# Finer key loads with a bounded number in flight, and the softmax round trip interleaved between load parts on the sync queue

A Trainium2 kernel in raw Bass, reviewed for correctness before it was run.

## The reference

~~~python
import numpy as np
import jax
import jax.numpy as jnp
def _softmax(x, axis=-1):
    return jax.nn.softmax(x, axis=axis)
def _gelu(x):
    return jax.nn.gelu(x, approximate=True)
def _silu(x):
    return jax.nn.silu(x)
def _sigmoid(x):
    return jax.nn.sigmoid(x)
def _layernorm(x, axis=-1, eps=1e-05):
    m = jnp.mean(x, axis=axis, keepdims=True)
    v = jnp.var(x, axis=axis, keepdims=True)
    return (x - m) / jnp.sqrt(v + eps)
def _scatter_add(tgt, idx, src, axis=0):
    return tgt.at[idx].add(src)
def _segment_sum(src, seg, n):
    return jax.ops.segment_sum(src, seg, n)
kernel_name = 'mk_rec_standalone_d1_rec_r8_ef249e'
def setup_inputs(seed: int=0):
    np.random.seed(seed)
    _w = jnp.asarray
    def _rec_inputs():
        import jax
        import jax.numpy as jnp
        _rk = jax.random.key(seed)
        r_q = -9.80646e-05 + 1.00041 * jax.random.normal(jax.random.fold_in(_rk, 1), (2048, 128), jnp.float32)
        r_k = -9.97791e-05 + 0.999858 * jax.random.normal(jax.random.fold_in(_rk, 2), (2048, 200, 128), jnp.float32)
        r_mask = jax.random.randint(jax.random.fold_in(_rk, 3), (2048, 200), 0, 2, jnp.int32)
        return (r_q, r_k, r_mask)
    r_q, r_k, r_mask = _rec_inputs()
    def _L0_rec_setup():
        import jax, jax.numpy as jnp
        import numpy as np
        B, L, D, H = (512, 200, 128, 64)
        NEG = -1000000000.0
        key = jax.random.key(seed)
        ks = jax.random.split(key, 6)
        q = jax.random.normal(ks[0], (B, D), dtype=jnp.float32)
        k = jax.random.normal(ks[1], (B, L, D), dtype=jnp.float32)
        mask = jax.random.randint(ks[2], (B, L), 0, 2, dtype=jnp.int32)
        W1 = jax.random.normal(ks[3], (4 * D, H), dtype=jnp.float32) * (1.0 / np.sqrt(4 * D))
        b1 = jnp.zeros((H,), dtype=jnp.float32)
        alpha = jnp.full((1,), 0.25, dtype=jnp.float32)
        W2 = jax.random.normal(ks[4], (H, 1), dtype=jnp.float32) * (1.0 / np.sqrt(H))
        b2 = jnp.zeros((1,), dtype=jnp.float32)
        return {'q': q, 'k': k, 'mask': mask, 'W1': W1, 'b1': b1, 'alpha': alpha, 'W2': W2, 'b2': b2}
    _L0_rec_all = _L0_rec_setup()
    _L0_rec_in = {k: v for k, v in _L0_rec_all.items() if k in ('W1', 'b1', 'alpha', 'W2', 'b2')}
    del _L0_rec_all
    return {'r_q': r_q, 'r_k': r_k, 'r_mask': r_mask, 'L0_rec_W1': _L0_rec_in['W1'], 'L0_rec_b1': _L0_rec_in['b1'], 'L0_rec_alpha': _L0_rec_in['alpha'], 'L0_rec_W2': _L0_rec_in['W2'], 'L0_rec_b2': _L0_rec_in['b2']}
def reference(r_q, r_k, r_mask, L0_rec_W1, L0_rec_b1, L0_rec_alpha, L0_rec_W2, L0_rec_b2):
    import jax
    import jax.numpy as jnp
    def _L0_rec_ref(q, k, mask, W1, b1, alpha, W2, b2):
        import jax, jax.numpy as jnp
        import numpy as np
        B, L, D, H = (512, 200, 128, 64)
        NEG = -1000000000.0
        qe = jnp.broadcast_to(q[:, None, :], k.shape)
        feat = jnp.concatenate([qe, k, qe - k, qe * k], axis=-1)
        h = feat @ W1 + b1
        h = jnp.where(h >= 0, h, alpha[0] * h)
        a = (h @ W2 + b2)[..., 0]
        a = jnp.where(mask == 0, jnp.float32(NEG), a)
        w = jax.nn.softmax(a, axis=-1)
        return jnp.einsum('bl,bld->bd', w, k)
    y = _L0_rec_ref(r_q, r_k, r_mask, L0_rec_W1, L0_rec_b1, L0_rec_alpha, L0_rec_W2, L0_rec_b2)
    return y
_drawn_inputs = setup_inputs
def setup_inputs(seed=0):
    import zlib
    import numpy as np
    out = dict(_drawn_inputs(seed))
    spreads = {'L0_rec_b1': (0.0, 0.275)}
    factors = {}
    for name, (base, spread) in spreads.items():
        noise = np.random.default_rng([zlib.crc32(name.encode()), seed]).standard_normal(out[name].shape)
        drawn = base * np.exp(spread * noise) if base else spread * noise
        out[name] = jnp.asarray(drawn.astype(out[name].dtype))
    for name, factor in factors.items():
        out[name] = (out[name] * factor).astype(out[name].dtype)
    return out
~~~

## The kernel before

This version passed the check below.

~~~python
from contextlib import ExitStack
import concourse.bass as bass
from concourse import mybir
F32 = mybir.dt.float32
I32 = mybir.dt.int32
ALU = mybir.AluOpType
ACT = mybir.ActivationFunctionType
AX_X = mybir.AxisListType.X
P = 128
B, L, D, H = 2048, 200, 128, 64
SUB = 16
KP = P // SUB
J = L // KP
TILES = B // SUB
GT = 4
GROUPS = TILES // GT
SLOTS = 10
LAG = 6
AHEAD = SLOTS - LAG - 1
STEPS = TILES + LAG + 2
QUADS = 4
QP = P // QUADS
HALF_Q = QP // 2
BQ = SUB // QUADS
CD = D // QP
HALVES = 2
PAIRS = 4
TBUF = 3
CUTS = [0, 6, 12, 18, J]
PIECES = len(CUTS) - 1
HEAD_J = 12
HSETS = 3
NEG = -1000000000.0
def ge(eng, sem, value):
    if value > 0:
        eng.wait_ge(sem, value)
def attention_pooling(nc, r_q, r_k, r_mask, W1, b1, alpha, W2, b2, out):
    k_tiles = r_k.rearrange("(n b) (i j) d -> n (b i) (j d)", b=SUB, i=KP)
    mask_rows = r_mask.rearrange("(g s c w) l -> g c s w l", s=GT, c=QUADS, w=BQ)
    out_rows = out.rearrange("(g s c w) d -> g c s w d", s=GT, c=QUADS, w=BQ)
    q_rows = r_q.rearrange("(t y a w) d -> a y t (w d)", y=QP, a=QUADS, w=BQ)
    w1_rows = W1.rearrange("(f x) h -> x f h", x=QP)
    probs_dram = nc.dram_tensor("probs_scratch", [2, P, L], F32, kind="Internal").ap()
    probs_tiles = probs_dram.rearrange("x (c h s w) (i j) -> x h s c (w i) j", c=QUADS, h=2, s=GT, i=KP)[:, 0]
    with ExitStack() as ctx:
        def sb(name, shape, dt=F32):
            return ctx.enter_context(nc.sbuf_tensor(name, shape, dt))
        def ps(name, shape):
            return ctx.enter_context(nc.psum_tensor(name, shape, F32))
        def sem(name):
            return ctx.enter_context(nc.semaphore(name))
        keys = sb("keys", [P, SLOTS, J * D])
        keysT = sb("keysT", [P, TBUF, J * P])
        weff = sb("weff", [P, 2, BQ, CD, H])
        act = sb("act", [P, HALVES, QUADS, L])
        masks = sb("masks", [P, 2, L], I32)
        logits = sb("logits", [P, L])
        expd = sb("expd", [P, 2, L])
        probs_k = sb("probs_k", [P, 2, GT, J])
        pool_w = sb("pool_w", [P, 2, J, SUB])
        parts = sb("parts", [P, GT, D])
        pooled = sb("pooled", [P, 2, D])
        neg_max = sb("neg_max", [P, 1])
        exp_sum = sb("exp_sum", [P, 2])
        inv_sum = sb("inv_sum", [P, 2])
        own_b = sb("own_b", [P, SUB])
        quad_b = sb("quad_b", [P, SUB])
        place = sb("place", [P, GT, P])
        neg = sb("neg", [P, L])
        nshift = sb("nshift", [P, GROUPS])
        qX = sb("qX", [P, TILES, BQ, CD])
        wq = sb("wq", [P, CD, H])
        wk = sb("wk", [P, CD, H])
        al = sb("al", [P, 1])
        al1 = sb("al1", [P, 1])
        sgn2 = sb("sgn2", [P, 1])
        sgn = sb("sgn", [P, 1])
        wp = sb("wp", [P, CD, H])
        b1s = sb("b1s", [P, 1])
        b1c = sb("b1c", [P, 1])
        b2c = sb("b2c", [P, 1])
        w2c = sb("w2c", [P, 1])
        w2win = sb("w2win", [P, 2 * HALF_Q - 2])
        biast = sb("biast", [P, TILES, HALVES, QUADS])
        hP = ps("hP", [P, 6, 512])
        scoreP = ps("scoreP", [P, 512])
        poolP = ps("poolP", [P, 512])
        keys_in = [sem(f"keys_in{x}") for x in range(SLOTS)]
        mask_in = [sem(f"mask_in{x}") for x in range(2)]
        q_in = sem("q_in")
        w1_in = sem("w1_in")
        params_in = sem("params_in")
        consts_base = sem("consts_base")
        consts_done = sem("consts_done")
        zeroed = sem("zeroed")
        fold = sem("fold")
        qx_done = sem("qx_done")
        bias_mm = sem("bias_mm")
        bias_done = sem("bias_done")
        shift_mm = sem("shift_mm")
        keysT_done = sem("keysT_done")
        weffq_done = sem("weffq_done")
        weff_done = sem("weff_done")
        main_done = sem("main_done")
        t_done = sem("t_done")
        act_done = sem("act_done")
        score_done = sem("score_done")
        logits_ready = sem("logits_ready")
        scores_read = sem("scores_read")
        max_done = sem("max_done")
        exp_done = sem("exp_done")
        inv_done = sem("inv_done")
        probs_out = sem("probs_out")
        probs_in = [sem(f"probs_in{x}") for x in range(2 * GT)]
        poolw_done = sem("poolw_done")
        part_done = sem("part_done")
        parts_done = sem("parts_done")
        pooled_done = sem("pooled_done")
        pooled_moved = sem("pooled_moved")
        out_done = [sem(f"out_done{x}") for x in range(2)]
        w1 = act[:].rearrange("p k a l -> p (k a l)")[:, 0:4 * CD * H].rearrange("p (f c h) -> p f c h", f=4, c=CD)
        bias = keysT[:, 2, 0:TILES * HALVES * QUADS].rearrange("p (n k a) -> p n k a", k=HALVES, a=QUADS)
        q_sb = keys[:, SLOTS - 1, 0:B // P * D]
        block = ctx.enter_context(nc.Block())
        @block.sync
        def _(sp):
            def load_keys(n):
                for x in range(PIECES):
                    at = slice(CUTS[x] * D, CUTS[x + 1] * D)
                    sp.dma_start(keys[:, n % SLOTS, at], k_tiles[n][:, at]).then_inc(keys_in[n % SLOTS], 16)
            def load_mask(g):
                for c in range(QUADS):
                    sp.dma_start(masks[QP * c:QP * c + HALF_Q, g % 2, :],
                                 mask_rows[g, c]).then_inc(mask_in[g % 2], 16)
            sp.dma_start(al[:], alpha.rearrange("(a b) -> a b", b=1).broadcast_to([P, 1])).then_inc(params_in, 16)
            sp.dma_start(b2c[:], b2.rearrange("(a b) -> a b", b=1).broadcast_to([P, 1])).then_inc(params_in, 16)
            for r in range(2):
                sp.dma_start(b1c[H * r:H * r + H, :], b1.rearrange("(a b) -> a b", b=1)).then_inc(params_in, 16)
                sp.dma_start(w2c[H * r:H * r + H, :], W2).then_inc(params_in, 16)
            for a in range(QUADS):
                sp.dma_start(q_sb[QP * a:QP * a + QP, :].rearrange("y (t e) -> y t e", e=BQ * D),
                             q_rows[a]).then_inc(q_in, 16)
            for a in range(QUADS):
                sp.dma_start(w1[QP * a:QP * a + QP].rearrange("x f c h -> x (f c) h"),
                             w1_rows).then_inc(w1_in, 16)
            load_keys(0)
            for n in range(1, SLOTS):
                if n == 3:
                    sp.wait_ge(zeroed, 1)
                    load_mask(0)
                    load_mask(1)
                if n == SLOTS - 1:
                    sp.wait_ge(qx_done, 1)
                load_keys(n)
            for n in range(STEPS):
                if SLOTS <= n + AHEAD < TILES:
                    sp.wait_ge(part_done, n + AHEAD - SLOTS + 1)
                    load_keys(n + AHEAD)
                g = n // GT - 1
                if n % GT == 1 and 0 <= g < GROUPS - 2:
                    sp.wait_ge(scores_read, g + 1)
                    load_mask(g + 2)
                if n % GT == 0 and 0 <= g < GROUPS:
                    sp.wait_ge(exp_done, g + 1)
                    ge(sp, poolw_done, (g - 1) * GT)
                    sp.dma_start(probs_dram[g % 2], expd[:, g % 2, :]).then_inc(probs_out, 16)
                    sp.wait_ge(probs_out, (g + 1) * 16)
                    for t in range(GT):
                        sp.dma_start(probs_k[:, g % 2, t, :], probs_tiles[g % 2, t]
                                     ).then_inc(probs_in[GT * (g % 2) + t], 16)
                m = n - 1 - LAG
                if m % GT == GT - 1 and 0 <= m < TILES:
                    g = m // GT
                    sp.wait_ge(pooled_moved, g + 1)
                    for c in range(QUADS):
                        sp.dma_start(out_rows[g, c], pooled[QP * c:QP * c + HALF_Q, g % 2, :]
                                     ).then_inc(out_done[g % 2], 16)
            for x in range(2):
                sp.wait_ge(out_done[x], 16 * QUADS * (GROUPS // 2))
        @block.gpsimd
        def _(pool):
            g_ = nc.gpsimd
            def weights(n):
                ge(pool, weff_done, n)
                ge(pool, main_done, PAIRS * (n - 1))
                g_.tensor_tensor(weff[:, n % 2, :, :, :], qX[:, n, :, :].unsqueeze(3).broadcast_to([P, BQ, CD, H]),
                                 wp[:].unsqueeze(1).broadcast_to([P, BQ, CD, H]), ALU.mult
                                 ).then_inc(weffq_done, 1)
                pool.wait_ge(weffq_done, n + 1)
                g_.tensor_tensor(weff[:, n % 2, :, :, :], weff[:, n % 2, :, :, :],
                                 wk[:].unsqueeze(1).broadcast_to([P, BQ, CD, H]), ALU.add
                                 ).then_inc(weff_done, 1)
            g_.memset(own_b[:], 1.0).then_inc(consts_base, 1)
            g_.memset(quad_b[:], 0.0).then_inc(consts_base, 1)
            g_.memset(place[:], 0.0).then_inc(consts_base, 1)
            pool.wait_ge(fold, 7)
            pool.wait_ge(qx_done, 1)
            weights(0)
            pool.wait_ge(consts_base, 3)
            g_.affine_select(out=own_b[:], in_=own_b[:], compare_op=ALU.is_ge, fill=0.0, base=0,
                             pattern=[[-KP, SUB]], channel_multiplier=1).then_inc(consts_base, 1)
            pool.wait_ge(consts_base, 4)
            g_.affine_select(out=own_b[:], in_=own_b[:], compare_op=ALU.is_ge, fill=0.0, base=KP - 1,
                             pattern=[[KP, SUB]], channel_multiplier=-1).then_inc(consts_base, 1)
            for c in range(QUADS):
                pool.wait_ge(consts_base, 5 + c)
                g_.affine_select(out=quad_b[:], in_=quad_b[:], compare_op=ALU.not_equal, fill=1.0,
                                 base=-QP * c, pattern=[[-1, SUB]], channel_multiplier=1
                                 ).then_inc(consts_base, 1)
            pool.wait_ge(consts_base, 5 + QUADS)
            for t in range(GT):
                g_.tensor_copy(place[:, t, :].rearrange("p (c z) -> p c z", c=QUADS)[:, :, BQ * t:BQ * t + BQ],
                               quad_b[:].rearrange("p (c w) -> p c w", c=QUADS)).then_inc(consts_done, 1)
            for n in range(STEPS):
                if n + 1 < TILES:
                    weights(n + 1)
                m = n + 1 - LAG
                if 0 <= m < TILES:
                    g, t = m // GT, m % GT
                    pool.wait_ge(probs_in[GT * (g % 2) + t], (g // 2 + 1) * 16)
                    ge(pool, part_done, m - 1)
                    g_.tensor_tensor(pool_w[:, m % 2, :, :],
                                     probs_k[:, g % 2, t, :].unsqueeze(2).broadcast_to([P, J, SUB]),
                                     own_b[:].unsqueeze(1).broadcast_to([P, J, SUB]), ALU.mult
                                     ).then_inc(poolw_done, 1)
        @block.scalar
        def _(act_e):
            a_ = nc.scalar
            def scale_pair(p):
                if not 0 <= p < PAIRS * TILES:
                    return
                n, k, pair = p // PAIRS, p // 2 % 2, p % 2
                act_e.wait_ge(main_done, p + 1)
                if pair == 0:
                    ge(act_e, score_done, HALVES * (n - 1) + k + 1)
                for a in (2 * pair, 2 * pair + 1):
                    a_.activation(act[:, k, a, :], hP[:, 2 * (p % HSETS) + a % 2, 0:L], ACT.Identity,
                                  bias=biast[:, n, k, a:a + 1], scale=al[:]).then_inc(t_done, 1)
            def fill(g):
                a_.activation(logits[:], neg[:], ACT.Identity, bias=nshift[:, g:g + 1]).then_inc(logits_ready, 1)
            a_.preload_act_table(ACT.Exp)
            act_e.wait_ge(bias_done, QUADS + 1)
            for n in range(STEPS):
                m = n - 1 - LAG
                if 0 <= m < TILES:
                    act_e.wait_ge(part_done, m + 1)
                    ge(act_e, pooled_done, m // GT)
                    a_.activation(parts[:, m % GT, :], poolP[:, 0:D], ACT.Copy).then_inc(parts_done, 1)
                scale_pair(PAIRS * n - 1)
                scale_pair(PAIRS * n)
                if n == 0:
                    act_e.wait_ge(fold, 11)
                    fill(0)
                g = n // GT - 1
                if n % GT == 0 and 0 <= g < GROUPS:
                    act_e.wait_ge(max_done, g + 1)
                    ge(act_e, probs_out, (g - 1) * 16)
                    ge(act_e, inv_done, g - 1)
                    a_.activation(expd[:, g % 2, :], logits[:], ACT.Exp, bias=neg_max[:],
                                  accum_out=exp_sum[:, g % 2:g % 2 + 1]).then_inc(exp_done, 1)
                    if g + 1 < GROUPS:
                        act_e.wait_ge(exp_done, g + 1)
                        fill(g + 1)
                if m % GT == GT - 1 and 0 <= m < TILES:
                    g = m // GT
                    act_e.wait_ge(pooled_done, g + 1)
                    act_e.wait_ge(inv_done, g + 1)
                    ge(act_e, out_done[g % 2], g // 2 * 16 * QUADS)
                    a_.activation(pooled[:, g % 2, :], poolP[:, D:2 * D], ACT.Copy,
                                  scale=inv_sum[:, g % 2:g % 2 + 1]).then_inc(pooled_moved, 1)
                scale_pair(PAIRS * n + 1)
                scale_pair(PAIRS * n + 2)
        @block.vector
        def _(dve):
            v_ = nc.vector
            def transpose_piece(n, piece):
                if n >= TILES:
                    return
                if piece == 0:
                    dve.wait_ge(keys_in[n % SLOTS], (n // SLOTS + 1) * 16 * PIECES)
                    ge(dve, main_done, PAIRS * (n + 1 - TBUF))
                j0, j1 = CUTS[piece:piece + 2]
                v_.transpose(keysT[:, n % TBUF, j0 * D:j1 * D], keys[:, n % SLOTS, j0 * D:j1 * D]).then_inc(keysT_done, 1)
            def activate(p):
                if not 0 <= p < PAIRS * TILES:
                    return
                k, pair = p // 2 % 2, p % 2
                dve.wait_ge(t_done, 2 * p + 2)
                bank = 2 * (p % HSETS)
                v_.tensor_tensor(act[:, k, 2 * pair:2 * pair + 2, :], hP[:, bank:bank + 2, 0:L],
                                 act[:, k, 2 * pair:2 * pair + 2, :], ALU.max).then_inc(act_done, 1)
            def mask_scores(g):
                dve.wait_ge(score_done, HALVES * GT * (g + 1))
                dve.wait_ge(logits_ready, g + 1)
                dve.wait_ge(mask_in[g % 2], (g // 2 + 1) * (16 * QUADS))
                v_.copy_predicated(logits[:].rearrange("p (i j) -> p i j", i=KP),
                                   masks[:, g % 2, :].rearrange("p (i j) -> p i j", i=KP),
                                   scoreP[:, 0:L].rearrange("p (j i) -> p i j", i=KP)
                                   ).then_inc(scores_read, 1)
                dve.wait_ge(scores_read, g + 1)
                ge(dve, exp_done, g)
                v_.tensor_reduce(neg_max[:], logits[:], AX_X, ALU.max, negate=True).then_inc(max_done, 1)
            v_.memset(masks[:].rearrange("p a l -> p (a l)"), 0).then_inc(zeroed, 1)
            v_.memset(scoreP[:], 0.0)
            v_.memset(poolP[:], 0.0)
            v_.memset(w2win[:], 0.0).then_inc(zeroed, 1)
            v_.memset(neg[:], NEG).then_inc(zeroed, 1)
            dve.wait_ge(q_in, 16 * QUADS)
            v_.transpose(qX[:].rearrange("p (t y) w c -> p t (w c) y", y=QP), q_sb).then_inc(qx_done, 1)
            dve.wait_ge(w1_in, 16 * QUADS)
            dve.wait_ge(params_in, 6 * 16)
            v_.tensor_scalar(sgn2[:], al[:], 1.0, 2.0, ALU.is_le, ALU.mult).then_inc(fold, 1)
            v_.tensor_tensor(wq[:], w1[:, 0, :, :], w1[:, 2, :, :], ALU.add).then_inc(fold, 1)
            v_.tensor_tensor(wk[:], w1[:, 1, :, :], w1[:, 2, :, :], ALU.subtract).then_inc(fold, 1)
            dve.wait_ge(fold, 1)
            v_.tensor_scalar(sgn[:], sgn2[:], 1.0, None, ALU.subtract).then_inc(fold, 1)
            dve.wait_ge(fold, 4)
            v_.tensor_scalar(wk[:], wk[:], sgn[:], None, ALU.mult).then_inc(fold, 1)
            v_.tensor_scalar(wp[:], w1[:, 3, :, :], sgn[:], None, ALU.mult).then_inc(fold, 1)
            v_.tensor_scalar(wq[:], wq[:], sgn[:], None, ALU.mult).then_inc(fold, 1)
            v_.tensor_scalar(b1s[:], b1c[:], sgn[:], None, ALU.mult).then_inc(fold, 1)
            v_.tensor_scalar(al1[:], al[:], 1.0, None, ALU.subtract).then_inc(fold, 1)
            dve.wait_ge(zeroed, 2)
            for r in range(2):
                mm = v_.tensor_scalar(w2win[H * r:H * r + H, HALF_Q - 2 + r:HALF_Q - 1 + r], w2c[H * r:H * r + H, :],
                                      sgn[H * r:H * r + H, :], None, ALU.mult)
            mm.then_inc(fold, 1)
            for piece in range(2):
                transpose_piece(0, piece)
            dve.wait_ge(bias_mm, 1)
            dve.wait_ge(fold, 9)
            for a in range(QUADS):
                v_.tensor_scalar(bias[:, :, :, a], hP[:, a, 0:TILES * HALVES].rearrange("p (n k) -> p n k", k=HALVES),
                                 b1s[:], None, ALU.add).then_inc(bias_done, 1)
            dve.wait_ge(bias_done, QUADS)
            v_.tensor_scalar(biast[:], bias[:], al1[:], None, ALU.mult).then_inc(bias_done, 1)
            for piece in range(2, 4):
                transpose_piece(0, piece)
            dve.wait_ge(shift_mm, 1)
            v_.tensor_scalar(nshift[:], scoreP[:, 0:GROUPS], b2c[:], -1.0, ALU.add, ALU.mult).then_inc(fold, 1)
            for piece in range(2):
                transpose_piece(1, piece)
            for n in range(STEPS):
                g = n // GT - 1
                group = n % GT == 0 and 0 <= g < GROUPS
                transpose_piece(n + 1, 2)
                activate(PAIRS * n - 1)
                transpose_piece(n + 1, 3)
                activate(PAIRS * n)
                if group:
                    mask_scores(g)
                transpose_piece(n + 2, 0)
                activate(PAIRS * n + 1)
                if group:
                    dve.wait_ge(exp_done, g + 1)
                    ge(dve, pooled_moved, g - 1)
                    v_.reciprocal(inv_sum[:, g % 2:g % 2 + 1], exp_sum[:, g % 2:g % 2 + 1]).then_inc(inv_done, 1)
                transpose_piece(n + 2, 1)
                activate(PAIRS * n + 2)
        @block.tensor
        def _(pe):
            t_ = nc.tensor
            def pair_block(p, c):
                n, k, pair = p // PAIRS, p // 2 % 2, p % 2
                kT = keysT[:, n % TBUF, :].rearrange("p (j c y) -> p j c y", j=J, c=CD)
                for a in (2 * pair, 2 * pair + 1):
                    for r in range(2):
                        w = 2 * k + r
                        mm = t_.matmul(hP[H * r:H * r + H, 2 * (p % HSETS) + a % 2, 0:L],
                                       weff[QP * a:QP * a + QP, n % 2, w, c, :],
                                       kT[QP * a:QP * a + QP, :, c, KP * w:KP * w + KP],
                                       start=(c == 0), stop=(c == CD - 1))
                return mm
            def first_layer(p):
                begins = p < PAIRS * TILES
                if begins:
                    if p % PAIRS == 0:
                        pe.wait_ge(keysT_done, PIECES * (p // PAIRS + 1))
                        pe.wait_ge(weff_done, p // PAIRS + 1)
                    ge(pe, act_done, p - HSETS + 1)
                for c in range(CD // 2):
                    if p > 0:
                        mm = pair_block(p - 1, c + CD // 2)
                        if c == CD // 2 - 1:
                            mm.then_inc(main_done, 1)
                    if begins:
                        pair_block(p, c)
            def second_layer(n, k):
                pe.wait_ge(act_done, PAIRS * n + 2 * k + 2)
                if n == 0 and k == 0:
                    pe.wait_ge(fold, 11)
                if n % GT == 0 and k == 0:
                    ge(pe, scores_read, n // GT)
                t = HALVES * (n % GT) + k
                for a in range(QUADS):
                    mm = t_.matmul(scoreP[QP * a:QP * a + HALF_Q, 0:L],
                                   w2win[:, HALF_Q - 2 - 2 * t:2 * HALF_Q - 2 - 2 * t],
                                   act[:, k, a, :], start=(t == 0), stop=(t == HALVES * GT - 1))
                mm.then_inc(score_done, 1)
            def pool_keys(m, j0, j1):
                if j0 == 0:
                    pe.wait_ge(poolw_done, m + 1)
                    ge(pe, parts_done, m)
                    ge(pe, pooled_moved, m // GT)
                for j in range(j0, j1):
                    c = j % QUADS
                    mm = t_.matmul(poolP[QP * c:QP * c + SUB, 0:D], pool_w[:, m % 2, j, :],
                                   keys[:, m % SLOTS, j * D:(j + 1) * D], start=(j < QUADS), stop=(j + QUADS >= J))
                if j1 == J:
                    mm.then_inc(part_done, 1)
            def add_parts(g):
                pe.wait_ge(consts_done, GT)
                pe.wait_ge(parts_done, GT * (g + 1))
                for t in range(GT):
                    mm = t_.matmul(poolP[:, D:2 * D], place[:, t, :], parts[:, t, :], start=(t == 0),
                                   stop=(t == GT - 1))
                mm.then_inc(pooled_done, 1)
            pe.wait_ge(fold, 7)
            pe.wait_ge(qx_done, 1)
            q_cols = qX[:].rearrange("p n (k r) c -> p r c n k", r=2)
            for c in range(CD):
                for a in range(QUADS):
                    for r in range(2):
                        mm = t_.matmul(hP[H * r:H * r + H, a, 0:TILES * HALVES], wq[QP * a:QP * a + QP, c, :],
                                       q_cols[QP * a:QP * a + QP, r, c], start=(c == 0), stop=(c == CD - 1))
            mm.then_inc(bias_mm, 1)
            pe.wait_ge(fold, 10)
            pe.wait_ge(bias_done, QUADS)
            by_group = bias[:].rearrange("p (g s) k a -> p s k a g", s=GT)
            for s in range(GT):
                for k in range(HALVES):
                    t = HALVES * s + k
                    for a in range(QUADS):
                        mm = t_.matmul(scoreP[QP * a:QP * a + HALF_Q, 0:GROUPS],
                                       w2win[:, HALF_Q - 2 - 2 * t:2 * HALF_Q - 2 - 2 * t], by_group[:, s, k, a, :],
                                       start=(t == 0), stop=(t == HALVES * GT - 1))
            mm.then_inc(shift_mm, 1)
            for n in range(STEPS):
                m = n - LAG
                late = n > LAG and m % GT == 0
                if n < TILES:
                    first_layer(PAIRS * n)
                    first_layer(PAIRS * n + 1)
                if n == TILES:
                    first_layer(PAIRS * n)
                if late and m <= TILES:
                    add_parts(m // GT - 1)
                if 0 <= m < TILES and not late:
                    pool_keys(m, 0, HEAD_J)
                if 0 <= n - 1 < TILES:
                    second_layer(n - 1, 1)
                if n < TILES:
                    first_layer(PAIRS * n + 2)
                    first_layer(PAIRS * n + 3)
                if 0 <= m < TILES:
                    pool_keys(m, 0 if late else HEAD_J, J)
                if n < TILES:
                    second_layer(n, 0)
_INS = ["r_q", "r_k", "r_mask", "L0_rec_W1", "L0_rec_b1", "L0_rec_alpha", "L0_rec_W2", "L0_rec_b2"]
def kernel(**inputs):
    import numpy as np
    import concourse.bacc as bacc
    from concourse.bass_utils import run_bass_kernel_spmd
    nc = bacc.Bacc("TRN2", target_bir_lowering=False, num_devices=1)
    arrays, args = {}, []
    for name in _INS:
        a = np.ascontiguousarray(inputs[name])
        arrays[f"in_{name}"] = a
        args.append(nc.dram_tensor(f"in_{name}", a.shape, mybir.dt.from_np(a.dtype), kind="ExternalInput").ap())
    args.append(nc.dram_tensor("out_rows", (B, D), F32, kind="ExternalOutput").ap())
    attention_pooling(nc, *args)
    r = run_bass_kernel_spmd(nc, [arrays], core_ids=[0])
    return r.results[0]["out_rows"]
~~~

## The change

Each tile's key load is cut into eight parts instead of four. Before issuing a part, the sync engine waits for the part four places earlier, so only a short window of bulk key transfers is queued at any time. The write of the exponentials to DRAM, their reload as `probs_k`, and the mask loads are placed between key parts so that these small transfers do not sit behind a whole tile. The wait on `probs_out` moves to the next step, so the sync engine no longer stalls on the DRAM write straight after issuing it.

~~~diff
--- before.py
+++ after.py
@@ -27,8 +27,11 @@
 PAIRS = 4
 TBUF = 3
 CUTS = [0, 6, 12, 18, J]
 PIECES = len(CUTS) - 1
+LOAD_CUTS = [0, 3, 6, 9, 12, 15, 18, 21, J]
+PARTS = len(LOAD_CUTS) - 1
+WINDOW = 4
 HEAD_J = 12
 HSETS = 3
 NEG = -1000000000.0
 def ge(eng, sem, value):
@@ -123,12 +126,17 @@
         q_sb = keys[:, SLOTS - 1, 0:B // P * D]
         block = ctx.enter_context(nc.Block())
         @block.sync
         def _(sp):
+            def load_part(n, x):
+                n_, x_ = (n, x - WINDOW) if x >= WINDOW else (n - 1, x - WINDOW + PARTS)
+                if n_ >= 0:
+                    sp.wait_ge(keys_in[n_ % SLOTS], (n_ // SLOTS * PARTS + x_ + 1) * 16)
+                at = slice(LOAD_CUTS[x] * D, LOAD_CUTS[x + 1] * D)
+                sp.dma_start(keys[:, n % SLOTS, at], k_tiles[n][:, at]).then_inc(keys_in[n % SLOTS], 16)
             def load_keys(n):
-                for x in range(PIECES):
-                    at = slice(CUTS[x] * D, CUTS[x + 1] * D)
-                    sp.dma_start(keys[:, n % SLOTS, at], k_tiles[n][:, at]).then_inc(keys_in[n % SLOTS], 16)
+                for x in range(PARTS):
+                    load_part(n, x)
             def load_mask(g):
                 for c in range(QUADS):
                     sp.dma_start(masks[QP * c:QP * c + HALF_Q, g % 2, :],
                                  mask_rows[g, c]).then_inc(mask_in[g % 2], 16)
@@ -152,23 +160,28 @@
                 if n == SLOTS - 1:
                     sp.wait_ge(qx_done, 1)
                 load_keys(n)
             for n in range(STEPS):
-                if SLOTS <= n + AHEAD < TILES:
-                    sp.wait_ge(part_done, n + AHEAD - SLOTS + 1)
-                    load_keys(n + AHEAD)
-                g = n // GT - 1
-                if n % GT == 1 and 0 <= g < GROUPS - 2:
-                    sp.wait_ge(scores_read, g + 1)
-                    load_mask(g + 2)
-                if n % GT == 0 and 0 <= g < GROUPS:
-                    sp.wait_ge(exp_done, g + 1)
-                    ge(sp, poolw_done, (g - 1) * GT)
-                    sp.dma_start(probs_dram[g % 2], expd[:, g % 2, :]).then_inc(probs_out, 16)
-                    sp.wait_ge(probs_out, (g + 1) * 16)
-                    for t in range(GT):
-                        sp.dma_start(probs_k[:, g % 2, t, :], probs_tiles[g % 2, t]
-                                     ).then_inc(probs_in[GT * (g % 2) + t], 16)
+                for x in range(PARTS):
+                    if SLOTS <= n + AHEAD < TILES:
+                        if x == 0:
+                            sp.wait_ge(part_done, n + AHEAD - SLOTS + 1)
+                        load_part(n + AHEAD, x)
+                    g = (n - 0) // GT - 1
+                    if n % GT == 0 and x == 5 and 0 <= g < GROUPS:
+                        sp.wait_ge(exp_done, g + 1)
+                        ge(sp, poolw_done, (g - 1) * GT)
+                        sp.dma_start(probs_dram[g % 2], expd[:, g % 2, :]).then_inc(probs_out, 16)
+                    g = (n - 1) // GT - 1
+                    if n % GT == 1 and x == 1 and 0 <= g < GROUPS:
+                        sp.wait_ge(probs_out, (g + 1) * 16)
+                        for t in range(GT):
+                            sp.dma_start(probs_k[:, g % 2, t, :], probs_tiles[g % 2, t]
+                                         ).then_inc(probs_in[GT * (g % 2) + t], 16)
+                    g = n // GT - 1
+                    if n % GT == 1 and x == PARTS // 2 and 0 <= g < GROUPS - 2:
+                        sp.wait_ge(scores_read, g + 1)
+                        load_mask(g + 2)
                 m = n - 1 - LAG
                 if m % GT == GT - 1 and 0 <= m < TILES:
                     g = m // GT
                     sp.wait_ge(pooled_moved, g + 1)
@@ -276,9 +289,9 @@
             def transpose_piece(n, piece):
                 if n >= TILES:
                     return
                 if piece == 0:
-                    dve.wait_ge(keys_in[n % SLOTS], (n // SLOTS + 1) * 16 * PIECES)
+                    dve.wait_ge(keys_in[n % SLOTS], (n // SLOTS + 1) * 16 * PARTS)
                     ge(dve, main_done, PAIRS * (n + 1 - TBUF))
                 j0, j1 = CUTS[piece:piece + 2]
                 v_.transpose(keysT[:, n % TBUF, j0 * D:j1 * D], keys[:, n % SLOTS, j0 * D:j1 * D]).then_inc(keysT_done, 1)
             def activate(p):
~~~

## The check

The check is the build for the chip, then a run in the instruction-level simulator with its race detector on. The run must end, and the outputs must be finite and agree with the reference within bounds. The ways it can end:

A. it passes
B. a data race: two accesses to the same memory (SBUF, PSUM or DRAM) that nothing orders, a PSUM bank conflict among them
C. a semaphore race: a wait that different increments can meet, or an increment or clear that is not ordered with a wait and can change what the wait sees
D. deadlock or hang: instructions wait on each other for ever, whether the build finds the cycle, the simulator stops, or the run times out
E. NaN or inf turns up in an output or on the way
F. wrong values: finite, but they differ from the reference by more than the check allows
G. a read of memory that was never written or still holds another tile's data, or an access out of bounds
H. the build refuses the kernel: no space, an operand or instruction that the hardware rules do not allow, or a check of the builder such as low-precision accumulation
I. the chip stops the program with an error

## The review, before the run

**Key data.** `load_part` issues eight DMAs per tile, each adding 16 to `keys_in[n % SLOTS]`. `LOAD_CUTS` covers 0..25 without gap or overlap. DVE waits for `(n // SLOTS + 1) * 16 * PARTS`, which is 128 per use of the slot and matches all eight parts. No transpose reads a part that has not landed. PE's pooling reads follow through `keysT_done`. Safe.

**Slot reuse.** Tile n+3 goes into the slot of tile n-7. At x == 0 the sync engine waits for `part_done` ≥ n-6, meaning tiles 0..n-7 are pooled. Parts 1..7 follow in program order. The load into slot 9, which aliases `q_sb`, still waits for `qx_done`. Safe.

**probs_out.** DMA g is issued at n = 4(g+1), x = 5. It is waited for at n = 4(g+1)+1, x = 1, before the `probs_k` reads. DMA g+1 is issued three steps later, so these increments stay ordered. ACT's `ge(act_e, probs_out, (g - 1) * 16)` is therefore unambiguous. `ge(sp, poolw_done, (g - 1) * GT)` still precedes the overwrite of `probs_dram[g % 2]` and of `probs_k`. The last group, g = 31, falls at n = 128 and 129, within STEPS = 136. Safe.

**Masks.** `scores_read` ≥ g+1 precedes `load_mask(g + 2)`. Each parity is still waited for at its full 64 per load. Safe.

**Deadlock.** At n = 4(g+1), parts 6 and 7 of tile n+3 are held behind `exp_done`. That exp needs scores through tile n-1 and, through DVE's order, keys only up to tile n+1. Pool first needs group g's `probs_in` at its iteration 4g+5, the same step in which the sync engine issues it. Every window wait names a part already issued. No cycle found.

**Window waits: the least trusted place.** `sp.wait_ge(keys_in[n_ % SLOTS], (n_ // SLOTS * PARTS + x_ + 1) * 16)` waits for an intermediate value of a semaphore that several DMAs in flight share.

Take `load_keys(0)`. Parts 0 to 3 are issued with no wait, all adding to `keys_in[0]`. Before part 4 the sync engine waits for 16. The code means "part 0 has landed", but part 1, 2 or 3 landing first also gives 16. So do four of the 16 engine completions from each of the four DMAs. Part 5 then waits for 32 with parts 1 to 4 possibly open, and so on.

The Trainium skill's DMA page says that DMAs from one issuing engine do not complete in FIFO order. It also says that two DMAs in flight on one semaphore can satisfy a wait for the earlier one too soon.

Parts 4..7 wait for 16..64 on their own slot. Parts 0..2 wait for 80, 96 and 112 on the previous slot, with its later parts possibly outstanding. Only part 3's wait, for 128, is a full count. Seven of the eight waits per tile are ambiguous in steady state.

The earlier version never did this. `keys_in`, `mask_in`, `q_in`, `w1_in` and `params_in` were waited for only at full counts. `probs_out` had one DMA at a time. The four `probs_k` loads, which are waited for singly, had a semaphore each.

No data depends on the window waits, so values should stay right. A race detector that follows semaphores can still object at the first of them, in the prologue. It would pass only if the detector takes DMAs of one queue to finish in order.

**Shapes and numerics.** Slices are contiguous along the free dimension. No arithmetic or dtype changed. No new uninitialised read.

A 22%, B 2%, C 70%, D 3%, E 0.5%, F 1%, G 0.5%, H 0.5%, I 0.5%

Forecast: C

## The result

The version failed with a semaphore race.

~~~text
SemaphoreRace: SP (I-71) waits for semaphore $100 keys_in0 >= 16, which can be met by SP (I-66) (incremented it to 16) and also by SP (I-69) (incremented it to 64): on hardware the wait may pass after either.
~~~

## The repair

A later version passed the same check. Against the failing version:

~~~diff
--- before.py
+++ after.py
@@ -88,7 +88,7 @@
         hP = ps("hP", [P, 6, 512])
         scoreP = ps("scoreP", [P, 512])
         poolP = ps("poolP", [P, 512])
-        keys_in = [sem(f"keys_in{x}") for x in range(SLOTS)]
+        keys_in = [sem(f"keys_in{x}") for x in range(WINDOW)]
         mask_in = [sem(f"mask_in{x}") for x in range(2)]
         q_in = sem("q_in")
         w1_in = sem("w1_in")
@@ -128,11 +128,10 @@
         @block.sync
         def _(sp):
             def load_part(n, x):
-                n_, x_ = (n, x - WINDOW) if x >= WINDOW else (n - 1, x - WINDOW + PARTS)
-                if n_ >= 0:
-                    sp.wait_ge(keys_in[n_ % SLOTS], (n_ // SLOTS * PARTS + x_ + 1) * 16)
+                i = n * PARTS + x
+                ge(sp, keys_in[i % WINDOW], i // WINDOW * 16)
                 at = slice(LOAD_CUTS[x] * D, LOAD_CUTS[x + 1] * D)
-                sp.dma_start(keys[:, n % SLOTS, at], k_tiles[n][:, at]).then_inc(keys_in[n % SLOTS], 16)
+                sp.dma_start(keys[:, n % SLOTS, at], k_tiles[n][:, at]).then_inc(keys_in[i % WINDOW], 16)
             def load_keys(n):
                 for x in range(PARTS):
                     load_part(n, x)
@@ -289,8 +288,11 @@
             def transpose_piece(n, piece):
                 if n >= TILES:
                     return
+                for x in range(PARTS):
+                    if CUTS[piece] <= LOAD_CUTS[x] < CUTS[piece + 1]:
+                        i = n * PARTS + x
+                        dve.wait_ge(keys_in[i % WINDOW], (i // WINDOW + 1) * 16)
                 if piece == 0:
-                    dve.wait_ge(keys_in[n % SLOTS], (n // SLOTS + 1) * 16 * PARTS)
                     ge(dve, main_done, PAIRS * (n + 1 - TBUF))
                 j0, j1 = CUTS[piece:piece + 2]
                 v_.transpose(keysT[:, n % TBUF, j0 * D:j1 * D], keys[:, n % SLOTS, j0 * D:j1 * D]).then_inc(keysT_done, 1)
~~~

## Which parts matter

Each of these was run through the same check:

- only the part of the repair at lines 91 to 91 (from `keys_in = [sem(f"keys_in{x}") for x in range(SLOTS)]`) of the failing version: was refused by the build ("IndexError: list index out of range /   line 128, in attention_pooling: @block.sync /   line 162, in _: load_keys(n)")
- only the part of the repair at lines 131 to 135 (from `n_, x_ = (n, x - WINDOW) if x >= WINDOW else (n - 1, x - WINDOW + PART`) of the failing version: deadlocked ("DeadlockException: Deadlock detected! / simulate(): machine quiescent with 25 timeline(s) still parked — deadlock: /   core 0 I-233: parked on SemWait { wait: SyncWait { sync_type: semaphore, id: 133, ant_name: Some("exp_done"), wait_mode: sem_ge_imm, wait_value: Some(1), wait_reg: None }, receive_overhead_ns: 0 }")
- only the part of the repair at lines 292 to 293 (from `if piece == 0:`) of the failing version: failed with a semaphore race, as before
- the repair without its part at lines 91 to 91 (from `keys_in = [sem(f"keys_in{x}") for x in range(SLOTS)]`) of the failing version: passed the check
- the repair without its part at lines 131 to 135 (from `n_, x_ = (n, x - WINDOW) if x >= WINDOW else (n - 1, x - WINDOW + PART`) of the failing version: was refused by the build ("IndexError: list index out of range /   line 128, in attention_pooling: @block.sync /   line 162, in _: load_keys(n)")
- the repair without its part at lines 292 to 293 (from `if piece == 0:`) of the failing version: was refused by the build ("IndexError: list index out of range /   line 483, in kernel: attention_pooling(nc, *args) /   line 285, in attention_pooling: @block.vector")

## Why

The fault is in the window wait of `load_part`: `sp.wait_ge(keys_in[n_ % SLOTS], (n_ // SLOTS * PARTS + x_ + 1) * 16)`. It is meant to say "the part four places back has landed". All eight parts of a tile add 16 to the same semaphore, `keys_in[n % SLOTS]`, and several of them can be open when the wait runs.

Take tile 0. For x = 0 to 3, `n_` is -1, so no wait is issued, and four DMAs go out on `keys_in[0]`. At x = 4, `n_` is 0 and `x_` is 0, so the wait is for 16. The author's reading needs part 0's 16. No wait orders the four DMAs' increments, so, as the message puts it, part 3's increment can also be the one that meets the wait.

The message says this: `keys_in0 >= 16` can be met by I-66, `incremented it to 16`, and by I-69, `incremented it to 64`. In issue order, 16 is the total after tile 0's first part and 64 the total after its fourth.

By the same arithmetic, in the first use of each slot (each later use adds 128), parts 4 to 7 wait for 16 to 64 on their own slot. Parts 0 to 2 wait for 80, 96 and 112 on the previous slot. Each is a partial count with later parts on the same semaphore possibly open. Part 3's wait for 128 is a full count. The tool names only the first wait; whether it would report each of the others is not shown.

The repair numbers the parts `i = n * PARTS + x` and gives each window position its own semaphore, `keys_in[i % WINDOW]`. The line `ge(sp, keys_in[i % WINDOW], i // WINDOW * 16)` waits for every earlier DMA on that semaphore before the next is issued on it. At most one DMA is open per semaphore, so each wait has one increment that can meet it. This cures the fault: the wait now proves that the part four places back has landed.

The DVE loop is the necessary companion, since the counts have moved to other semaphores. Each transpose piece covers exactly two load parts, and the loop waits for both at full count.

The runs bear this out:

- The DVE part alone fails with the same race, because the SP waits are unchanged.
- The `load_part` part alone deadlocks. Only `keys_in[0]` to `keys_in[3]` are then incremented. DVE's old wait for tile 4 is on `keys_in[4]`, in `transpose_piece(n + 2, 0)` at step 2. `mask_scores(0)` comes later in DVE's code, at step 4, and ACT's exp of group 0 needs its `max_done`. SP's wait on `exp_done` sits at its step 4, x = 5, after the key loads already issued. So SP waits for ACT, ACT for DVE (directly or through PE), and DVE for a semaphore nobody raises. The parked `exp_done` wait for 1 fits SP's; the message does not name the engine.
- The repair without line 91 passes, so shrinking the list to `WINDOW` has nothing to do with the cure. It only drops unused semaphores.
- The three runs with `IndexError` are less telling: line 91 alone, and the repair without either other part, fail because a four-entry list is indexed by `% SLOTS`.

The moved `probs_out` wait, the `probs_k` reloads and the mask loads are untouched by the repair and passed with it.

The evidence does not settle whether any output would differ. The failing version's results were not shown.

## On a chip

The wait could really pass early: the Trainium skill's DMA page says that an intermediate count does not tell which bytes have landed when DMAs in flight share a semaphore. By the code the harm here would be only to pacing, since the failing version's DVE waits for the full 128 per slot use and no read relies on a window wait; no chip run is shown.

## The review in hindsight

The review chose the right letter and named the wait that the tool reported. The deciding step was to write out tile 0: parts 0 to 3 "issued with no wait, all adding to `keys_in[0]`", then a wait for 16 that "part 1, 2 or 3 landing first also gives". Parts 0 and 3 are, in issue order, the message's pair I-66 and I-69.

Comparing with the earlier version helped too. There the shared semaphores `keys_in`, `mask_in`, `q_in`, `w1_in` and `params_in` were waited for only at full counts, so the partial counts were new with the change.

It left one doubt open, whether the detector takes DMAs of one queue to finish in order, and priced it at 22%. The message closes it: the detector does not. The review also kept the data argument apart from the semaphore argument, and did not let "values should stay right" count as a pass.

Its clearance of slot reuse, the moved `probs_out` wait and the masks agrees with the repaired version, which left those lines alone and passed.

## What to carry to other kernels

When a change adds throttling waits to a stream of DMAs, ask of each wait how many DMAs on that semaphore can be open when it runs. If more than one can, only the full count of all of them has a single meaning; a partial count does not name a DMA, even when no data depends on it. Give each position of the window its own semaphore and wait for its full count before reusing it. Move every consumer's wait in the same change: the producer half alone deadlocked here.
